# A change to a kernel

A Trainium2 kernel in Tile. Each change is traced through the code before it is run; then its result is given, and at the end why.

## The inputs

The reference program's inputs, by name, type and shape:

~~~text
x: float32 [32, 512, 256]
adj: float32 [512, 512]
L0_gnn_W1: float32 [512, 256]
L0_gnn_b1: float32 [256]
L0_gnn_W2: float32 [256, 1]
L0_gnn_b2: float32 [1]
L0_gnn_Wa: float32 [256, 256]
L0_gnn_ba: float32 [256]
L0_gnn_Wm: float32 [256, 256]
L0_gnn_bm: float32 [256]
L0_gnn_beta1: float32 []
L0_gnn_beta2: float32 []
L0_gnn_beta3: float32 []
L1_gnn_W: float32 [256, 256]
L1_gnn_b: float32 [256]
L2_gnn_W1: float32 [256, 256]
L2_gnn_W2: float32 [256]
L2_gnn_b2: float32 [1]
L2_gnn_bias2: float32 [256]
L3_gnn_W1: float32 [512, 256]
L3_gnn_b1: float32 [256]
L3_gnn_W2: float32 [256, 1]
L3_gnn_b2: float32 [1]
L3_gnn_Wa: float32 [256, 256]
L3_gnn_ba: float32 [256]
L3_gnn_Wm: float32 [256, 256]
L3_gnn_bm: float32 [256]
L3_gnn_beta1: float32 []
L3_gnn_beta2: float32 []
L3_gnn_beta3: float32 []
~~~

## The kernel

This version passes the check below. Parts that the changes do not touch are left out, as marked.

~~~python
from contextlib import ExitStack
import concourse.bass as bass
import concourse.tile as tile
from concourse import mybir
from concourse.masks import make_identity
from concourse._compat import with_exitstack
F32 = mybir.dt.float32
BF16 = mybir.dt.bfloat16
I32 = mybir.dt.int32
AF = mybir.ActivationFunctionType
ALU = mybir.AluOpType
AX = mybir.AxisListType
PSUM = bass.MemoryType.PSUM
P = 128
N = 512
D = 256
NC = N // P
DC = D // P
G = 32
NB = 4
HALF = NC // 2 * P
OWN = 8
PANELS = 2
LINES = PANELS * P
LEAD = 3
LEAD_AT_ENDS = 5
TAIL = 6
CELLS = HALF * N
ITEMS = NC * OWN + 2 * PANELS
SPARE = NC // 2 * OWN * P + LINES
GROUP = NB * D
HELD = 8
def mm(nc, out, pairs):
    for n, (lhsT, rhs) in enumerate(pairs):
        nc.tensor.matmul(out, lhsT, rhs, start=(n == 0), stop=(n == len(pairs) - 1))
class Model:
    def __init__(self, ctx, tc, a):
        nc = self.nc = tc.nc
        self.tc, self.a = tc, a
        const = self.const = ctx.enter_context(tc.tile_pool(name="const", bufs=1))
        self.ident = const.tile([P, P], F32, name="ident")
        make_identity(nc, self.ident)
        self.adj = const.tile([P, NC, N], F32, name="adj")
        for c in range(NC):
            nc.sync.dma_start(self.adj[:, c, :], a["adj"][c * P : (c + 1) * P, :])
        self.g0, self.g3 = self.gnn_first("L0_gnn"), self.gnn_first("L3_gnn")
    def rest(self, temp, psum):
        at = 0
        def raw(shape):
            nonlocal at
            n = shape[-1] * (shape[1] if len(shape) == 3 else 1)
            t = temp[:, at : at + n]
            at += n
            return t.rearrange("p (c d) -> p c d", c=shape[1]) if len(shape) == 3 else t
# ... lines 55 to 61 left out
    def bcast(self, name, n, pool=None):
        t = (pool or self.const).tile([P, n], F32, name=f"bc_{name}")
        self.nc.scalar.dma_start(t, self.a[name].partition_broadcast(P))
        return t
    def load(self, name, shape, view, pool=None):
        t = (pool or self.const).tile(shape, F32, name=f"w_{name}")
        self.nc.scalar.dma_start(t, view)
        return t
    def column(self, name):
        t = self.const.tile([P, DC, 1], F32, name=f"col_{name}")
        self.nc.sync.dma_start(t, self.a[name].rearrange("(c p o) -> p c o", p=P, o=1))
        return t
    def gnn_first(self, L):
# ... lines 75 to 78 left out
        w["W2bc"] = const.tile([P, D], F32, name=f"{L}_W2bc")
        nc.scalar.dma_start(w["W2bc"], a[f"{L}_W2"].rearrange("k o -> (k o)").partition_broadcast(P))
        w["b2"] = self.bcast(f"{L}_b2", 1)
        w["nb2"] = const.tile([P, 1], F32, name=f"{L}_nb2")
        w["bcol"] = const.tile([P, DC, 1], F32, name=f"{L}_bcol")
        if L == "L3_gnn":
            w["bbc"] = const.tile([P, D], F32, name=f"{L}_bbc")
        for key in ("Wa", "Wm"):
            w[key] = const.tile([P, DC, D], F32, name=f"{L}_{key}")
# ... lines 88 to 101 left out
    def gnn_scaled(self, w, beta, biases):
        nc = self.nc
        for key, n in (("Wa", 2), ("Wm", 3)):
            nc.vector.tensor_scalar(w[key], w[key], beta[n], None, ALU.mult)
            col, bc = biases[key]
            if n == 2:
                nc.vector.tensor_scalar(w["bcol"], col, beta[n], None, ALU.mult)
                nc.vector.tensor_scalar(w["bbc"], bc, beta[n], None, ALU.mult)
            else:
                nc.vector.scalar_tensor_tensor(w["bcol"], col, beta[n], w["bcol"], ALU.mult, ALU.add)
                nc.vector.scalar_tensor_tensor(w["bbc"], bc, beta[n], w["bbc"], ALU.mult, ALU.add)
    def others_loads(self, raw):
        nc, a, const = self.nc, self.a, self.const
        self.b_1 = self.column("L1_gnn_b")
        self.w2 = self.column("L2_gnn_W2")
        self.b2 = self.bcast("L2_gnn_b2", 1)
        self.bias2 = self.column("L2_gnn_bias2")
        self.W1_1, self.W1_2 = raw([P, DC, D]), raw([P, DC, D])
        nc.scalar.dma_start(self.W1_1, a["L1_gnn_W"].rearrange("(c p) d -> p c d", p=P))
        nc.scalar.dma_start(self.W1_2, a["L2_gnn_W1"].rearrange("(c p) i -> p c i", p=P))
        self.twob2 = const.tile([P, 1], F32, name="twob2")
        self.WT_1 = const.tile([P, DC, D], F32, name="WT_1")
        self.WT_2 = const.tile([P, DC, D + 1], F32, name="WT_2")
# ... lines 125 to 139 left out
    def adj_turned(self, c, psum):
        pt = psum()
        for r in range(NC):
            self.nc.tensor.transpose(pt[:, r * P : (r + 1) * P], self.adj[:, r, c * P : (c + 1) * P], self.ident)
        return pt
class Counts:
    def __init__(self, ctx, m):
        nc, tc, const = m.nc, m.tc, m.const
        self.lines = const.tile([P, NC], F32, name="lines")
        self.diag = const.tile([P, NC], F32, name="diag")
        self.excess = const.tile([1, 1], I32, name="excess")
        with tc.tile_pool(name="c_sb", bufs=2) as sb, tc.tile_pool(name="c_ps", bufs=1, space=PSUM) as ps:
            ones = sb.tile([P, N], F32, name="c_ones", bufs=1)
            nc.vector.memset(ones, 1.0)
            count = sb.tile([P, NC], F32, name="count", bufs=1)
            there = sb.tile([P, NC], F32, name="c_there", bufs=1)
            for c in range(NC):
                cs, at = slice(c * P, (c + 1) * P), slice(c, c + 1)
                mask = sb.tile([P, N], F32, name="mask")
# ... lines 159 to 161 left out
                junk = sb.tile([P, P], F32, name="djunk")
# ... lines 163 to 168 left out
            pc = ps.tile([1, NC], F32, name="pc")
            nc.tensor.matmul(pc, ones[:, 0:1], self.lines, start=True, stop=True)
            half = sb.tile([1, 2], F32, name="half")
            nc.vector.tensor_reduce(half, pc.rearrange("p (h c) -> p h c", h=2), AX.X, ALU.add)
            most = sb.tile([1, 1], F32, name="most")
            nc.vector.tensor_reduce(most, half, AX.X, ALU.max)
            nc.vector.tensor_scalar(self.excess, most, float(-LINES), None, ALU.add)
def item_of(c, k):
    return c * OWN + k
def panel_of(half, q):
    return NC * OWN + half * PANELS + q
class Edges:
    def __init__(self, m, pool):
        nc = self.nc = m.nc
        self.m = m
        self.iu = pool.tile([P, 2 * PANELS], I32, name="iu")
        self.iv, self.cell = (pool.tile([P, ITEMS], I32, name=n) for n in ("iv", "cell"))
        self.value = pool.tile([P, ITEMS], F32, name="value")
        self.inode = pool.tile([P, 2 * PANELS], I32, name="inode")
# ... lines 188 to 195 left out
        self.order = order
    def value_of(self, j):
        k = self.order.index(j)
        return self.value[:, k : k + 1]
    def half_of(self, j):
        return j // OWN // 2 if j < NC * OWN else (j - NC * OWN) // PANELS
    def build(self, counts, adjT, lists, psum, big, tmp):
        nc, m = self.nc, self.m
        n_small = 1024
        def sheet(n):
            nonlocal n_small
            t = fl[:, n_small : n_small + n]
            n_small += n
            return t
# ... lines 210 to 214 left out
        before = fl[:, 0:P]
        nc.gpsimd.memset(before, 1.0)
        nc.gpsimd.affine_select(before, before, [[1, P]], ALU.is_gt, 0.0, 0, -1)
        line = fl[:, P : P + LINES]
        nc.gpsimd.iota(line, [[1, LINES]], 0, 0, allow_small_or_imprecise_dtypes=True)
        off = fl[:, 384:512]
        nc.vector.tensor_scalar(off, m.ident, -1.0, 1.0, ALU.mult, ALU.add)
        ones = fl[:, 512 : 512 + N]
        nc.vector.memset(ones, 1.0)
        step, halfstep = sheet(OWN), sheet(OWN)
        nc.gpsimd.iota(step, [[1, OWN]], 1, 0, allow_small_or_imprecise_dtypes=True)
        nc.vector.tensor_scalar(halfstep, step, -0.5, None, ALU.add)
        row = sheet(NC)
        nc.gpsimd.iota(row, [[0, 2], [P, 2]], 0, 1, allow_small_or_imprecise_dtypes=True)
# ... lines 229 to 233 left out
        rows = []
        for _ in range(2):
            rows.append(big(F32, 2048).rearrange("p (c a v) -> p c a v", c=2, a=2))
        rows = [rows[c // 2][:, c % 2] for c in range(NC)]
# ... lines 238 to 253 left out
        nc.vector.tensor_tensor(end, pb, counts.lines, ALU.add)
        bf2 = big(BF16, 4096)
        full = bf2[:, 0 : NC * LINES].rearrange("p (c s) -> p c s", c=NC)
        for c in (0, 2, 1, 3):
            at = slice(c, c + 1)
            pr = psum()
            mm(nc, pr, [(maskT[:, r, c * P : (c + 1) * P], upto[:, r, :]) for r in range(NC)])
            nc.vector.tensor_scalar(rows[c][:, 0, :], pr, base[:, at], None, ALU.add)
            nc.sync.dma_start(lists[c * P : (c + 1) * P, :], rows[c].rearrange("p a v -> p (a v)"))
            nc.gpsimd.tensor_scalar(full[:, c, :], line, end[:, at], None, ALU.is_ge)
            yield
        acc, v, there, t = (sheet(NC * OWN) for _ in range(4))
        for c in (0, 2, 1, 3):
            at = slice(c, c + 1)
            js = slice(c * OWN, (c + 1) * OWN)
            target, bias = sheet(OWN), sheet(OWN)
            nc.vector.tensor_scalar(target, step, base[:, at], None, ALU.add)
            nc.vector.tensor_scalar(bias, halfstep, base[:, at], None, ALU.add)
            for k in range(OWN):
                j = slice(c * OWN + k, c * OWN + k + 1)
                junk = bf2[:, 2048 + k % 2 * N :][:, 0:N]
                nc.vector.scalar_tensor_tensor(
                    junk,
                    rows[c][:, 0, :],
                    target[:, k : k + 1],
                    rows[c][:, 1, :],
                    ALU.is_equal,
                    ALU.mult,
                    accum_out=self.value_of(c * OWN + k),
                )
                junk = bf2[:, 3072 + k % 2 * N :][:, 0:N]
                nc.scalar.activation(
                    junk, rows[c][:, 0, :], AF.Sign, bias=bias[:, k : k + 1], scale=-1.0, accum_out=acc[:, j]
                )
                if k % 2:
                    yield
            nc.vector.tensor_scalar(v[:, js], acc[:, js], 0.5, float(N // 2), ALU.mult, ALU.add)
            self.slots(js, v, there, t, row[:, at], spare)
            yield
        js = slice(NC * OWN, ITEMS)
        pu = psum()[:, 0 : 2 * PANELS]
        ones_bf = bf2[:, 1024:1025]
        nc.vector.memset(ones_bf, 1.0)
        for k in range(2 * PANELS):
            h, q = divmod(k, PANELS)
            mm(nc, pu[:, k : k + 1], [(full[:, h * 2 + c, q * P : (q + 1) * P], ones_bf) for c in range(2)])
        u, node, slot, start, sp, v, there, t = (sheet(2 * PANELS) for _ in range(8))
        nc.vector.tensor_scalar(u, pu, float(HALF - 1), None, ALU.min)
        nc.vector.tensor_copy(node, u)
        nc.vector.tensor_scalar(node[:, PANELS:], u[:, PANELS:], float(HALF), None, ALU.add)
        inode = self.inode
        nc.vector.tensor_copy(inode, node)
        nc.vector.tensor_scalar(self.iu, node, 2.0, None, ALU.mult)
        nc.gpsimd.iota(slot, [[0, 2], [P, PANELS]], 0, 1, allow_small_or_imprecise_dtypes=True)
        nc.vector.tensor_scalar(start, u, float(N), None, ALU.mult)
        nc.vector.tensor_scalar(sp, slot, float(CELLS + NC // 2 * OWN * P), None, ALU.add)
        nc.vector.tensor_scalar(t, slot, 1.0, None, ALU.add)
        yield
        gots = []
        for k in range(2 * PANELS):
            gots.append(tmp.tile([P, 2 * N], F32, name=f"got{k}", tag=("h1", "hT1", "mhT0", "hWa0")[k]))
            index = bass.IndirectOffsetOnAxis(ap=inode[:, k : k + 1], axis=0)
            nc.gpsimd.indirect_dma_start(out=gots[k], out_offset=None, in_=lists, in_offset=index)
        yield
        for k in range(2 * PANELS):
            at = slice(k, k + 1)
            rank, adj = gots[k][:, 0:N], gots[k][:, N:]
            junk = bf2[:, 2048 + k % 2 * N :][:, 0:N]
            nc.vector.scalar_tensor_tensor(
                junk, rank, t[:, at], adj, ALU.is_equal, ALU.mult, accum_out=self.value_of(NC * OWN + k)
            )
            nc.vector.scalar_tensor_tensor(junk, rank, slot[:, at], ones, ALU.is_le, ALU.mult, accum_out=v[:, at])
            yield
        self.slots(js, v, there, t, start, sp, 0)
        yield
    def slots(self, js, v, there, t, start, spare, off=None):
        nc = self.nc
        at = js if off is None else slice(off, off + js.stop - js.start)
        v, there, t, spare = v[:, at], there[:, at], t[:, at], spare[:, at]
        nc.vector.tensor_scalar(there, v, float(N), None, ALU.is_lt)
        nc.vector.tensor_scalar(v, v, float(N - 1), None, ALU.min)
        nc.vector.tensor_scalar(self.iv[:, js], v, 2.0, 1.0, ALU.mult, ALU.add)
        if off is None:
            nc.vector.scalar_tensor_tensor(t, v, start, spare, ALU.add, ALU.subtract)
        else:
            nc.vector.tensor_tensor(t, v, start, ALU.add)
            nc.vector.tensor_tensor(t, t, spare, ALU.subtract)
        nc.vector.tensor_tensor(t, t, there, ALU.mult)
        nc.vector.tensor_tensor(self.cell[:, js], t, spare, ALU.add)
class Group:
    def __init__(self, sp, w, name):
        self.w = w
        self.table = sp.dram.tile([2 * N, GROUP], F32, name=f"table_{name}")
        self.cells = sp.cells[name[0]]
        self.s = sp.grp.tile([P, ITEMS, NB], F32, name=f"s{name[0]}")
        self.self_s = sp.grp.tile([P, NC, NB], F32, name=f"self_s{name[0]}")
def by_two(t, n=2):
    return t.rearrange("p (c d) -> p c d", c=n)
class Sparse:
    def __init__(self, ctx, m, counts, xr, outr, B):
        self.m, self.nc, self.tc, self.counts = m, m.nc, m.tc, counts
        tc = m.tc
        self.xr, self.outr = xr, outr
        pool = lambda n, b, **k: ctx.enter_context(tc.tile_pool(name=n, bufs=b, **k))
        self.dram = pool("dram", 1, space=bass.MemoryType.DRAM)
        self.cells = {
            k: [self.dram.tile([CELLS + SPARE, NB], F32, name=f"cells_{k}{q}") for q in range(2)] for k in "03"
        }
        self.lists = self.dram.tile([N, 2 * N], F32, name="lists")
        self.x2s = self.dram.tile([B, P, NC, D], F32, name="x2s")
        self.xT, self.x2T = (self.dram.tile([B, P, DC, N], F32, name=n) for n in ("xT", "x2T"))
        self.e = Edges(m, pool("edges", 1))
        self.adjT = pool("adjT1", 1).tile([P, NC, N], F32, name="adjT")
        self.grp = pool("grp", 2)
        self.act, self.small, self.gath = pool("act", 1), pool("small", 2), pool("gath", 5)
        self.ps = pool("ps", 7, space=PSUM)
        self.ps_f1 = pool("ps_f1", 1, space=PSUM)
        self.later, self.bigs, self.given, self.marks = None, 0, None, {}
    def psum(self):
        return self.ps.tile([P, N], F32, name="pst", tag="pst")
    def weave(self, streams):
        order = []
        for k, (_, times, _) in enumerate(streams):
            order += [(at, k, j) for j, at in enumerate(times)]
        due, running = [], set()
        def run(k, j):
            g, times = streams[k][:2]
            room = next(g, None)
            if j == len(times) - 1:
                for _ in g:
                    raise AssertionError("more pieces than told")
            return room
        def fill(upto):
            while len(due) > upto:
                run(*due.pop(0))
        for _, k, j in sorted(order):
# ... lines 390 to 406 left out
    def last_of(self, engine):
        for i in reversed(self.nc.cur_bb.bb.instructions):
            if i.engine == engine:
                return i.name
    def mark(self):
        for engine, names in self.marks.items():
            names.append(self.last_of(engine))
    def behind(self, ins):
        names = self.marks.setdefault(ins.ins.engine, [])
        if len(names) > 1 and names[-2]:
            order = mybir.DependencyInfo(mybir.DependencyClass.NoSync, mybir.DependencyReason.DATA)
            self.tc.add_manual_dep(ins.ins, names[-2], order, reason="behind the middle stage")
    def big(self, dtype, n, layer=None):
        self.bigs += 1
        if layer is None:
            layer = 3 if self.bigs <= NC else 0
        return self.act.tile([P, n], dtype, name="big", tag=f"SA{layer}", bufs=NC)
    def setup(self):
        for w in (self.m.g0, self.m.g3):
            self.nc.vector.tensor_scalar(w["nb2"], w["b2"], -1.0, None, ALU.mult)
        self.zero = self.act.tile([P, GROUP], F32, name="zero", tag="hWa3")
        self.nc.gpsimd.memset(self.zero, 0.0)
        edges = self.built = self.e.build(self.counts, self.adjT, self.lists, self.psum, self.big, self.act)
        for _ in range(NC):
            next(edges)
            yield
        self.rest = self.m.rest(self.big(F32, 2048), self.psum)
# ... lines 434 to 436 left out
        for _ in range(NC + 2 * (OWN // 2 + 1)):
            next(edges)
            yield
    def zeros_behind(self):
        self.zeros(self.cells["3"])
        yield
    def zeros(self, cells):
        for c in cells:
            flat = c[0:CELLS, :].rearrange("(q p a) b -> q p (a b)", q=4, p=P)
            for q in range(4):
                self.nc.sync.dma_start(flat[q], self.zero)
    def setup_behind(self):
        yield from self.built
    def setup_rest(self):
        yield from self.rest
    def turned(self, h, name, tag=None):
        nc = self.nc
        hT = self.act.tile([P, DC, N], F32, name=name, tag=tag or name)
        for c in range(DC):
            pt = self.psum()
            for r in range(NC):
                nc.tensor.transpose(pt[:, r * P : (r + 1) * P], h[:, r, c * P : (c + 1) * P], self.m.ident)
            nc.scalar.copy(hT[:, c, :], pt)
        return hT
    def pre(self, g, b, hT):
        nc, w = self.nc, g.w
        rows = g.table.rearrange("(c p k) (b d) -> p c k b d", p=P, k=2, b=NB)
        for c in range(NC):
            cs = slice(c * P, (c + 1) * P)
            if c % 2 == 0:
                two = [self.psum() for _ in range(2)]
                for k, pp in enumerate(two):
                    ks = slice((c + k) * P, (c + k + 1) * P)
                    nc.tensor.matmul(pp, hT[:, 0, ks], w["W1"][:, 0::DC, :], start=True, stop=False)
            pp = two[c % 2]
            nc.tensor.matmul(pp, hT[:, 1, cs], w["W1"][:, 1::DC, :], start=False, stop=True)
            puv = self.small.tile([P, 2, D], F32, name="puv", bufs=3)
            nc.vector.tensor_tensor(puv[:, 0, :], pp[:, 0:D], w["b1bc"], ALU.add)
            nc.scalar.copy(puv[:, 1, :], pp[:, D:])
            both = self.small.tile([P, D], F32, name="both", bufs=1)
            nc.vector.tensor_tensor(both, pp[:, D:], puv[:, 0, :], ALU.add)
            nc.vector.scalar_tensor_tensor(
                both, both, 0.0, w["W2bc"], ALU.max, ALU.mult, accum_out=g.self_s[:, c, b : b + 1]
            )
            self.settle()
            self.later = lambda c=c, puv=puv: nc.sync.dma_start(rows[:, c, :, b, :], puv)
            yield
    def settle(self):
        if self.later:
            self.later()
        self.later = None
    def exp_of(self, w, t):
        self.behind(self.nc.scalar.activation(t, t, AF.Exp, bias=w["nb2"], scale=-1.0))
    def sigmoid_of(self, t):
        self.behind(self.nc.vector.tensor_scalar(t, t, 1.0, None, ALU.add))
        self.nc.vector.reciprocal(t, t)
    def put(self, g, half, at, s):
        self.nc.gpsimd.indirect_dma_start(
            out=g.cells[half], out_offset=bass.IndirectOffsetOnAxis(ap=at, axis=0), in_=s, in_offset=None
        )
    def fetch(self, rows, g, at):
        self.nc.gpsimd.indirect_dma_start(
            out=rows, out_offset=None, in_=g.table, in_offset=bass.IndirectOffsetOnAxis(ap=at, axis=0)
        )
    def edges(self, g, spare=()):
        nc, e, w = self.nc, self.e, g.w
        flat = "p c b -> p (c b)"
# ... lines 504 to 507 left out
        mine = {}
        places = g.table.rearrange("(c p k) n -> c k p n", p=P, k=2)
        def own_1():
            self.sigmoid_of(own)
            diag = self.counts.diag.unsqueeze(2).to_broadcast([P, NC, NB])
            nc.vector.tensor_tensor(g.self_s, g.self_s, diag, ALU.mult)
            for q in range(2):
                diagonal = g.cells[q][q * HALF : q * HALF + HALF * (N + 1), :]
                diagonal = diagonal.rearrange("(c p a) b -> p c a b", p=P, a=N + 1)[:, :, 0, :]
                nc.sync.dma_start(diagonal, g.self_s[:, 2 * q : 2 * q + 2, :])
        def run_1(ks):
            self.sigmoid_of(g.s[:, ks, :].rearrange(flat))
            value = e.value[:, ks].unsqueeze(2).to_broadcast([P, ks.stop - ks.start, NB])
            nc.vector.tensor_tensor(g.s[:, ks, :], g.s[:, ks, :], value, ALU.mult)
            for k in range(ks.start, ks.stop):
                j = e.order[k]
                ready.append((e.half_of(j), e.cell[:, j : j + 1], g.s[:, k, :]))
        def fetch(n):
            j = e.order[n]
            c = j // OWN
            if c >= NC or c not in mine:
                t = self.gath.tile([P, GROUP], F32, name="mine", bufs=3)
# ... lines 530 to 536 left out
            if tag := tags[n % len(tags)]:
                rows = self.act.tile([P, GROUP], F32, name="rows_more", tag=tag)
            else:
                rows = self.gath.tile([P, GROUP], F32, name="rows")
            self.fetch(rows, g, e.iv[:, j : j + 1])
            fetched[n] = rows, t
        def put():
            at = next((n for n, r in enumerate(ready) if r[0] != self.half), 0)
            if ready:
                r = ready.pop(at)
                self.half = r[0]
                self.put(g, *r)
        def sums(k, rows):
            for b in range(NB):
                part = rows[:, b * D : (b + 1) * D]
                self.behind(nc.scalar.activation(part, part, AF.Identity, accum_out=g.s[:, k, b : b + 1]))
# ... lines 553 to 589 left out
        for _, f in todo:
            f()
        for _ in range(TAIL - 1):
# ... lines 593 to 597 left out
    def load(self, g, layer):
        tiles = []
        for c in range(NC):
            t = self.act.tile([P, N, NB], F32, name=f"SA{layer}", bufs=NC)
            cells = g.cells[c // 2][c % 2 * P * N : (c % 2 + 1) * P * N, :]
            self.nc.gpsimd.dma_start(t.rearrange("p v b -> p (v b)"), cells.rearrange("(p v) b -> p (v b)", p=P))
            tiles.append(t)
        return tiles
    def hWa(self, g, hT, layer, hWa=None):
        nc, w = self.nc, g.w
        if hWa is None:
            hWa = self.act.tile([P, NC, D], F32, name=f"hWa{layer}")
        for c in range(0, NC, 2):
            pp = self.psum()
            for k in range(2):
                cs = slice((c + k) * P, (c + k + 1) * P)
                mm(nc, pp[:, k * D : (k + 1) * D], [(hT[:, d, cs], w["Wa"][:, d, :]) for d in range(DC)])
            nc.scalar.copy(hWa[:, c : c + 2, :], by_two(pp))
            yield hWa
    def mhT(self, h, hT, layer, mhT=None):
        nc = self.nc
        if mhT is None:
            mhT = self.act.tile([P, DC, N], F32, name=f"mhT{layer}")
        for c in range(DC):
            pm = self.psum()
            mm(nc, pm, [(h[:, r, c * P : (c + 1) * P], self.m.adj[:, r, :]) for r in range(NC)])
            nc.vector.tensor_tensor(mhT[:, c, :], pm, hT[:, c, :], ALU.mult)
            yield mhT
    def first(self, g, i):
        def load(b):
            h = self.act.tile([P, NC, D], F32, name="h0", tag="h", bufs=2)
            self.nc.sync.dma_start(h, self.xr[i + b])
            return h
        h = load(0)
        for b in range(NB):
            ahead = load(b + 1) if b < NB - 1 else None
            hT = self.turned(h, "hT0", "hT")
            yield
            self.nc.scalar.dma_start(self.xT[i + b], hT)
            yield from self.pre(g, b, hT)
            h = ahead
        self.settle()
    def middle_before(self, g0, i):
        self.given = []
        for b in range(NB):
            h, hT = self.fresh(i + b)
            hT = hT()
            both = self.big(F32, 2048, 3).rearrange("p (k n) -> p k n", k=2)
            hWa = both[:, 0, :].rearrange("p (c d) -> p c d", c=NC)
            mhT = both[:, 1, :].rearrange("p (c n) -> p c n", c=DC)
            for _ in self.hWa(g0, hT, 0, hWa):
                yield
            for _ in self.mhT(h, hT, 0, mhT):
                yield
            self.given.append((hWa, mhT))
    def middle(self, g0, g3, i):
        SA = self.load(g0, 0)
        given, self.given = self.given, None
        h, hT = self.fresh(i, given)
        hT = hT()
        hWa = None
        if not given:
            for hWa in self.hWa(g0, hT, 0):
                yield
        flat = self.flat(SA, 0)
        for b in range(NB):
            keep = [h, hT, hWa, flat]
            yield from self.middle_one(g0, g3, b, i + b, SA, keep, given)
            h, hT, hWa, flat = keep
        self.settle()
    def flat(self, SA, b):
        flat = self.act.tile([P, NC, N], F32, name="flat", tag="eT")
        for r in range(NC):
            self.nc.scalar.copy(flat[:, r, :], SA[r][:, :, b])
        return flat
    def fresh(self, i, given=None):
        h = None
        if not given:
            h = self.act.tile([P, NC, D], F32, name="h1")
            self.nc.sync.dma_start(h, self.xr[i])
        def turned():
            hT = self.act.tile([P, DC, N], F32, name="hT1")
            self.nc.sync.dma_start(hT, self.xT[i])
            return hT
        return h, turned
    def middle_one(self, g0, g3, b, i, SA, keep, given):
        nc, m, w = self.nc, self.m, g0.w
        act, small, psum = self.act, self.small, self.psum
        h, hT, hWa, flat = keep
        if given:
            hWa, mhT = given[b]
        else:
            for mhT in self.mhT(h, hT, 0):
                yield
        zT = hT
        sums = []
        for c in range(DC):
            cs = slice(c * P, (c + 1) * P)
            pz = psum()
            for r in range(NC):
                nc.tensor.matmul(pz, hWa[:, r, cs], flat[:, r, :], start=(r == 0), stop=False)
            sums.append(pz)
            yield
        for c, pz in enumerate(sums):
            cs = slice(c * P, (c + 1) * P)
            nc.scalar.activation(zT[:, c, :], hT[:, c, :], AF.Identity, bias=w["bcol"][:, c, :], scale=w["beta1"])
            for d in range(DC):
# ... lines 705 to 710 left out
        zW = act.tile([P, NC, D], F32, name="zW", tag="hWa0")
# ... lines 712 to 723 left out
        yT = act.tile([P, DC, N], F32, name="yT")
# ... lines 725 to 730 left out
        feats = act.tile([P, NC, D + 1], F32, name="feats", tag="mhT0")
        eT = act.tile([P, NC, N], F32, name="eT")
# ... lines 733 to 749 left out
        fcol = small.tile([P, NC, 1], F32, name="fcol", bufs=1)
        nc.vector.tensor_scalar(fcol, feats[:, :, D : D + 1], m.twob2, None, ALU.add)
        f1 = self.ps_f1.tile([P, N], F32, name="f1")
# ... lines 753 to 757 left out
        for ic in range(NC):
            cols = small.tile([P, 4], F32, name="cols", bufs=4)
            mn, total, rs = (cols[:, k : k + 1] for k in range(3))
            ex = small.tile([P, N], F32, name="ex", bufs=4)
# ... lines 762 to 789 left out
        for c in range(0, NC, 2):
# ... lines 791 to 795 left out
            x2 = small.tile([P, 2, D], F32, name="x2", tag="ex", bufs=4)
            nc.scalar.copy(x2, by_two(pt))
            nc.scalar.dma_start(self.x2s[i][:, c : c + 2, :], x2)
            yield
    def put_back(self, eT, ic, ex):
        nc = self.nc
        pt = self.psum()
        for jc in range(NC):
            js = slice(jc * P, (jc + 1) * P)
            nc.tensor.transpose(pt[:, js], ex[:, js], self.m.ident)
        nc.scalar.copy(eT[:, :, ic * P : (ic + 1) * P], by_two(pt, NC))
    def x2_of(self, i):
        h = self.act.tile([P, NC, D], F32, name="h3", tag="h", bufs=2)
        self.nc.sync.dma_start(h, self.x2s[i])
        return h
    def x2T_of(self, i):
        hT = self.act.tile([P, DC, N], F32, name="hT3", tag="hT")
        self.nc.sync.dma_start(hT, self.x2T[i])
        return hT
    def last_before(self, g, i):
        self.ends = []
        for b in range(NB):
            h, hT = self.x2_of(i + b), self.x2T_of(i + b)
            both = self.big(F32, 2048, 0).rearrange("p (k n) -> p k n", k=2)
            hWa = both[:, 0, :].rearrange("p (c d) -> p c d", c=NC)
            mhT = both[:, 1, :].rearrange("p (c n) -> p c n", c=DC)
            for _ in self.hWa(g, hT, 3, hWa):
                yield
            for _ in self.mhT(h, hT, 3, mhT):
                yield
            self.ends.append((hWa, mhT))
    def last_behind(self, g, i):
        ahead = [self.x2_of(i), self.x2_of(i + 1)]
        SA = self.load(g, 3)
        for b in range(NB):
            o = ahead.pop(0)
            yield from self.sums(g, b, o, o, SA, *self.ends[b])
            self.nc.sync.dma_start(self.outr[i + b], o)
            if b < NB - 2:
                ahead.append(self.x2_of(i + b + 2))
    def sums(self, g, b, h, o, SA, hWa, mhT):
        nc, w = self.nc, g.w
        bias = w["bbc"].unsqueeze(1).to_broadcast([P, 2, D])
# ... lines 839 to 861 left out
    def last(self, g, i):
        nc = self.nc
        h, hT = self.x2_of(i), self.x2T_of(i)
        SA = self.load(g, 3)
        ahead = self.x2_of(i + 1)
        done = None
        for b in range(NB):
            for hWa in self.hWa(g, hT, 3):
                yield
            if done is not None:
                nc.sync.dma_start(self.outr[i + b - 1], done)
                if b < NB - 1:
                    ahead = self.x2_of(i + b + 1)
            for mhT in self.mhT(h, hT, 3):
                yield
            if b < NB - 1:
                hT = self.x2T_of(i + b + 1)
            yield from self.sums(g, b, h, h, SA, hWa, mhT)
            done, h = h, ahead
        nc.sync.dma_start(self.outr[i + NB - 1], done)
def even(n):
    return [1.0] * n
FIRST, LAST, AHEAD, BEHIND = even(NB * 5 + 1), even(NB * 8 + 1), even(NB * 4 + 1), even(NB * 4 + 1)
def spread(shares, a, b):
    times, at = [], 0.0
    for share in shares:
        times.append(a + (b - a) * at / sum(shares))
        at += share
    return times
def edge_times(ahead, a, b, behind, lead=LEAD):
    step = (b - a) / ITEMS
    first = [ahead + j * min(step, (a - ahead) / lead) for j in range(lead)]
    return first + spread(even(ITEMS), a, b) + spread(even(TAIL), b, behind)
def middle_shares(given):
    hWa = [] if given else [1.7, 1.7]
    shares = list(hWa)
    for b in range(NB):
        more = hWa if b < NB - 1 else []
        shares += [] if given else [2.8, 2.8]
        shares += [3.4, 3.4, 1.0, 2.7]
        shares += [1.7, 3.4, 2.8, 4.5] + [0.9] * NC
        shares += [0.4, 0.4, 0.4, 1.0, 0.4, 1.0] + more + [1.5, 1.5]
        shares += [2.8, 4.5] + [0.4] * NC + [0.5, 0.5]
    return shares + [0.1]
@with_exitstack
def sparse_path(ctx, m, counts, xr, outr, B):
    sp = Sparse(ctx, m, counts, xr, outr, B)
    last = B // NB - 1
    streams = [
        (sp.setup(), spread(even(NC + 1 + NC + 2 * (OWN // 2 + 1) + 1), -0.40, -0.295), ""),
        (sp.setup_behind(), spread(even(2 * (OWN // 2 + 1) + 2 * PANELS + 4), -0.285, -0.16), ""),
        (sp.setup_rest(), spread(even(7), -0.26, -0.20), ""),
        (sp.zeros_behind(), spread(even(2), 0.15, 0.2), ""),
    ]
    for t in range(last + 1):
        g0, g3 = Group(sp, m.g0, f"0_{t}"), Group(sp, m.g3, f"3_{t}")
        start, end = (max(0.0, k - 0.47) for k in (t, t + 1))
        if t == 0:
            first = spread(FIRST, -0.385, -0.30)
            edges0 = edge_times(-0.292, -0.27, -0.03, -0.02, LEAD_AT_ENDS)
        elif t == 1:
            first = spread(FIRST, -0.28, -0.06)
            edges0 = edge_times(0.02, 0.07, start - 0.06, start - 0.04)
        else:
            first = spread(FIRST, start - 0.86, start - 0.6)
            edges0 = edge_times(start - 0.552, start - 0.505, start - 0.06, start - 0.04)
        edges3 = edge_times(end + 0.003, end + 0.05, end + 0.48, end + 0.54)
        behind = end + 0.56, end + 1.13
        if t == last - 1:
            edges3 = edge_times(end + 0.003, end + 0.05, end + 0.46, end + 0.5)
            behind = end + 0.7, end + 1.06
        if t == last:
            end -= 0.2
            edges3 = edge_times(end + 0.003, end + 0.02, end + 0.45, end + 0.46, LEAD_AT_ENDS)
            behind = end + 0.29, end + 0.45
        streams += [
            (sp.first(g0, t * NB), first, "fill"),
            (sp.edges(g0, ("yT", "mhT3") if t == 0 else ()), edges0, ""),
            (sp.middle(g0, g3, t * NB), spread(middle_shares(t == 0), start, end), "main"),
            (sp.edges(g3, ("yT", "h1", "hT1") if t == last else ()), edges3, "free"),
        ]
        if t == 0:
            streams.append((sp.middle_before(g0, 0), spread(AHEAD, -0.15, -0.03), ""))
        if t < last:
            streams.append((sp.last(g3, t * NB), spread(LAST, *behind), "fill"))
        else:
            streams.append((sp.last_before(g3, t * NB), spread(AHEAD, *behind), ""))
            streams.append((sp.last_behind(g3, t * NB), spread(BEHIND, end + 0.5, end + 0.6), ""))
    sp.weave(streams)
@with_exitstack
def dense_path(ctx, m, xr, outr, B):
    nc, tc, a = m.nc, m.tc, m.a
    keep = ctx.enter_context(tc.tile_pool(name="keep", bufs=1))
    act = ctx.enter_context(tc.tile_pool(name="dact", bufs=1))
    hidp = ctx.enter_context(tc.tile_pool(name="hid", bufs=4))
    small = ctx.enter_context(tc.tile_pool(name="dsmall", bufs=2))
    ps_s = ctx.enter_context(tc.tile_pool(name="ps_s", bufs=2, space=PSUM))
    ps = ctx.enter_context(tc.tile_pool(name="dps", bufs=5, space=PSUM))
    def psum(n=N):
        t = ps.tile([P, N], F32, name="dpst", tag="dpst")
        return t[:, 0:n]
    q_bc = keep.tile([P, DC, P], F32, name="q_bc")
    ones_row = keep.tile([1, P], F32, name="ones_row")
    nc.vector.memset(ones_row, 1.0)
    for _ in m.rest(keep.tile([P, 2048], F32, name="raw"), psum):
# ... lines 967 to 969 left out
    adjT = keep.tile([P, NC, N], F32, name="adjT")
# ... lines 971 to 973 left out
    for w in (m.g0, m.g3):
        w = dict(w)
        L = w["L"]
        slide = keep.tile([P, DC, 2 * G - 1], F32, name=f"{L}_slide")
        nc.vector.memset(slide, 0.0)
        w2 = keep.tile([P, DC, 1], F32, name=f"{L}_w2")
# ... lines 980 to 982 left out
        b1 = keep.tile([P, DC, 1], F32, name=f"{L}_b1c")
# ... lines 984 to 986 left out
    g0, g3 = weights
    b_1 = keep.tile([1, D], F32, name="row_b_1")
    nc.gpsimd.dma_start(b_1, a["L1_gnn_b"].partition_broadcast(1))
    bias2 = keep.tile([P, D], F32, name="bc_bias2")
    nc.gpsimd.dma_start(bias2, a["L2_gnn_bias2"].partition_broadcast(P))
    def transposed(src, name):
        t = act.tile([P, DC, N], F32, name=name, tag="srcT", bufs=2)
        for c in range(DC):
            pt = psum()
            for r in range(NC):
                nc.tensor.transpose(pt[:, r * P : (r + 1) * P], src[:, r, c * P : (c + 1) * P], m.ident)
            nc.vector.tensor_copy(t[:, c, :], pt)
        return t
    def gnn(h, w, dest):
        hT = transposed(h, "dhT")
        puT = act.tile([P, DC, N], F32, name="puT")
        pvT = act.tile([P, DC, N], F32, name="pvT")
# ... lines 1004 to 1011 left out
        mT = act.tile([P, DC, N], F32, name="mT")
# ... lines 1013 to 1016 left out
        SA = act.tile([P, NC, N], F32, name="dSA")
        turn = 0
        for uc in range(NC):
            s = ps_s.tile([P, N], F32, name="ds")
            for t in range(G):
                for kc in range(DC):
                    hid = hidp.tile([P, P // G, N], F32, name="hid")
# ... lines 1024 to 1041 left out
        aT = act.tile([P, DC, N], F32, name="aT")
# ... lines 1043 to 1057 left out
    def layer1(z):
        msgT = act.tile([P, DC, N], F32, name="msgT")
# ... lines 1060 to 1063 left out
        y = act.tile([P, NC, D], F32, name="y")
# ... lines 1065 to 1073 left out
    def layer2(y):
        yT = transposed(y, "dyT")
        f1 = act.tile([P, N], F32, name="df1")
# ... lines 1077 to 1079 left out
        feats = act.tile([P, NC, D + 1], F32, name="dfeats")
        fcol = act.tile([P, NC, 1], F32, name="dfcol")
        yb = act.tile([P, NC, D], F32, name="dyb")
# ... lines 1083 to 1089 left out
        o = act.tile([P, NC, D], F32, name="dx2")
        for ic in range(NC):
            t = small.tile([P, N], F32, name="dlogit")
            nc.vector.tensor_scalar(t, f1, fcol[:, ic, :], None, ALU.add)
            l = small.tile([P, N], F32, name="dleaky")
            nc.vector.scalar_tensor_tensor(l, t, 0.01, t, ALU.mult, ALU.max)
            nc.vector.tensor_tensor(l, l, m.adj[:, ic, :], ALU.add)
            mx = small.tile([P, 1], F32, name="dmx")
            nc.vector.tensor_reduce(mx, l, AX.X, ALU.max)
            nmx = small.tile([P, 1], F32, name="dnmx")
            nc.vector.tensor_scalar(nmx, mx, -1.0, None, ALU.mult)
            ex = small.tile([P, N], F32, name="dex")
# ... lines 1102 to 1106 left out
            eT = small.tile([P, N], F32, name="deT")
# ... lines 1108 to 1110 left out
            rs = small.tile([P, 1], F32, name="drs")
# ... lines 1112 to 1114 left out
    with tc.For_i(0, B, 1) as i:
        h = act.tile([P, NC, D], F32, name="dh")
        nc.sync.dma_start(h, xr[bass.ds(i, 1)].rearrange("b p c d -> p (b c) d"))
        z = act.tile([P, NC, D], F32, name="dz")
        gnn(h, g0, lambda vc: z[:, vc, :])
        x2 = layer2(layer1(z))
        o = act.tile([P, NC, D], F32, name="do")
# ... lines 1122 to 1124 left out
def adj_seq_kernel(ctx: ExitStack, tc: tile.TileContext, a: dict, out: bass.AP):
    nc = tc.nc
    x = a["x"]
    B = x.shape[0]
    xr = x.rearrange("b (c p) d -> b p c d", p=P)
# ... lines 1130 to 1137 left out
_GNN = ["W1", "b1", "W2", "b2", "Wa", "ba", "Wm", "bm", "beta1", "beta2", "beta3"]
_INS = (
# ... lines 1140 to 1144 left out
_OUT = ((32, 512, 256), "float32")
def kernel(**inputs):
# ... lines 1147 to 1153 left out
    for name in _INS:
        v = _np.ascontiguousarray(_np.atleast_1d(inputs[name]))
        arrays[f"in_{name}_dram"] = v
        args[name] = nc.dram_tensor(f"in_{name}_dram", v.shape, _mybir.dt.from_np(v.dtype), kind="ExternalInput").ap()
    shape, dtype = _OUT
    out = nc.dram_tensor("out_0_dram", shape, _mybir.dt.from_np(_np.dtype(dtype)), kind="ExternalOutput").ap()
# ... lines 1160 to 1164 left out
~~~

## The check

Each version is built for the chip and then run in the instruction-level simulator with its race detector on. The run must end, and the outputs must be finite and agree with the reference within bounds. A version can fail by a data race, a semaphore race, a deadlock, NaN or inf, wrong values, a read of memory that it has not written, or a refusal by the build. The simulator fills memory that was never written with NaN and refuses most reads of bytes that still belong to an earlier tile. Tile gives a tile its slot at its first write; tiles of one tag take their slots in the order in which the code first writes them, while other ready work may be reordered; a deadlock over slots is found when the kernel is built. The race detector takes semaphore waits and drains, with what follows from them, as order. Queue order serves between TensorE's matmuls and transposes, except in the row-tile case below; on another engine it does not order a compute instruction's write after an earlier compute instruction's read, whatever the distance. It also counts as data races, when nothing orders them, two engines on one PSUM bank and 32-partition quadrant, reads included; two matmuls from different row tiles of one tiling mode into one bank and quadrant; and two Pool instructions in which different Q7 cores both read or both write the same 16 partitions, the cores being counted from each operand's start partition. A wait on an engine's compute instruction covers its earlier compute instructions. Most reads of SBUF or PSUM bytes last written under another tensor's name are refused, padding included.

## Change 1, to the kernel above

~~~diff
--- before.py
+++ after.py
@@ -264,6 +264,35 @@
             yield
         acc, v, there, t = (sheet(NC * OWN) for _ in range(4))
         for c in (0, 2, 1, 3):
+            if c == 1:
+                pu = psum()[:, 0 : 2 * PANELS]
+                ones_bf = bf2[:, 1024:1025]
+                nc.vector.memset(ones_bf, 1.0)
+                for k in range(2 * PANELS):
+                    h, q = divmod(k, PANELS)
+                    mm(nc, pu[:, k : k + 1], [(full[:, h * 2 + c, q * P : (q + 1) * P], ones_bf) for c in range(2)])
+                u, node, slot, start, sp, vp, therep, tp = (sheet(2 * PANELS) for _ in range(8))
+                nc.vector.tensor_scalar(u, pu, float(HALF - 1), None, ALU.min)
+                nc.vector.tensor_copy(node, u)
+                nc.vector.tensor_scalar(node[:, PANELS:], u[:, PANELS:], float(HALF), None, ALU.add)
+                inode = self.inode
+                nc.vector.tensor_copy(inode, node)
+                nc.vector.tensor_scalar(self.iu, node, 2.0, None, ALU.mult)
+                nc.gpsimd.iota(slot, [[0, 2], [P, PANELS]], 0, 1, allow_small_or_imprecise_dtypes=True)
+                nc.vector.tensor_scalar(start, u, float(N), None, ALU.mult)
+                nc.vector.tensor_scalar(sp, slot, float(CELLS + NC // 2 * OWN * P), None, ALU.add)
+                nc.vector.tensor_scalar(tp, slot, 1.0, None, ALU.add)
+                yield
+                gots = []
+                two = tmp.tile([P, 2, 2 * N], F32, name="got", tag="eT")
+                for k in range(2 * PANELS):
+                    if k < 2:
+                        gots.append(two[:, k, :])
+                    else:
+                        gots.append(tmp.tile([P, 2 * N], F32, name=f"got{k}", tag=("h1", "hT1")[k - 2]))
+                    index = bass.IndirectOffsetOnAxis(ap=inode[:, k : k + 1], axis=0)
+                    nc.gpsimd.indirect_dma_start(out=gots[k], out_offset=None, in_=lists, in_offset=index)
+                yield
             at = slice(c, c + 1)
             js = slice(c * OWN, (c + 1) * OWN)
             target, bias = sheet(OWN), sheet(OWN)
@@ -290,41 +319,16 @@
             nc.vector.tensor_scalar(v[:, js], acc[:, js], 0.5, float(N // 2), ALU.mult, ALU.add)
             self.slots(js, v, there, t, row[:, at], spare)
             yield
-        js = slice(NC * OWN, ITEMS)
-        pu = psum()[:, 0 : 2 * PANELS]
-        ones_bf = bf2[:, 1024:1025]
-        nc.vector.memset(ones_bf, 1.0)
-        for k in range(2 * PANELS):
-            h, q = divmod(k, PANELS)
-            mm(nc, pu[:, k : k + 1], [(full[:, h * 2 + c, q * P : (q + 1) * P], ones_bf) for c in range(2)])
-        u, node, slot, start, sp, v, there, t = (sheet(2 * PANELS) for _ in range(8))
-        nc.vector.tensor_scalar(u, pu, float(HALF - 1), None, ALU.min)
-        nc.vector.tensor_copy(node, u)
-        nc.vector.tensor_scalar(node[:, PANELS:], u[:, PANELS:], float(HALF), None, ALU.add)
-        inode = self.inode
-        nc.vector.tensor_copy(inode, node)
-        nc.vector.tensor_scalar(self.iu, node, 2.0, None, ALU.mult)
-        nc.gpsimd.iota(slot, [[0, 2], [P, PANELS]], 0, 1, allow_small_or_imprecise_dtypes=True)
-        nc.vector.tensor_scalar(start, u, float(N), None, ALU.mult)
-        nc.vector.tensor_scalar(sp, slot, float(CELLS + NC // 2 * OWN * P), None, ALU.add)
-        nc.vector.tensor_scalar(t, slot, 1.0, None, ALU.add)
-        yield
-        gots = []
-        for k in range(2 * PANELS):
-            gots.append(tmp.tile([P, 2 * N], F32, name=f"got{k}", tag=("h1", "hT1", "mhT0", "hWa0")[k]))
-            index = bass.IndirectOffsetOnAxis(ap=inode[:, k : k + 1], axis=0)
-            nc.gpsimd.indirect_dma_start(out=gots[k], out_offset=None, in_=lists, in_offset=index)
-        yield
         for k in range(2 * PANELS):
             at = slice(k, k + 1)
             rank, adj = gots[k][:, 0:N], gots[k][:, N:]
             junk = bf2[:, 2048 + k % 2 * N :][:, 0:N]
             nc.vector.scalar_tensor_tensor(
-                junk, rank, t[:, at], adj, ALU.is_equal, ALU.mult, accum_out=self.value_of(NC * OWN + k)
+                junk, rank, tp[:, at], adj, ALU.is_equal, ALU.mult, accum_out=self.value_of(NC * OWN + k)
             )
-            nc.vector.scalar_tensor_tensor(junk, rank, slot[:, at], ones, ALU.is_le, ALU.mult, accum_out=v[:, at])
-            yield
-        self.slots(js, v, there, t, start, sp, 0)
+            nc.vector.scalar_tensor_tensor(junk, rank, slot[:, at], ones, ALU.is_le, ALU.mult, accum_out=vp[:, at])
+            yield
+        self.slots(slice(NC * OWN, ITEMS), vp, therep, tp, start, sp, 0)
         yield
     def slots(self, js, v, there, t, start, spare, off=None):
         nc = self.nc
@@ -362,6 +366,7 @@
         self.lists = self.dram.tile([N, 2 * N], F32, name="lists")
         self.x2s = self.dram.tile([B, P, NC, D], F32, name="x2s")
         self.xT, self.x2T = (self.dram.tile([B, P, DC, N], F32, name=n) for n in ("xT", "x2T"))
+        self.mhTs = self.dram.tile([B, P, DC, N], F32, name="mhTs")
         self.e = Edges(m, pool("edges", 1))
         self.adjT = pool("adjT1", 1).tile([P, NC, N], F32, name="adjT")
         self.grp = pool("grp", 2)
@@ -438,13 +443,14 @@
             next(edges)
             yield
     def zeros_behind(self):
+        self.behind(self.nc.vector.memset(self.zero, 0.0))
         self.zeros(self.cells["3"])
         yield
     def zeros(self, cells):
         for c in cells:
             flat = c[0:CELLS, :].rearrange("(q p a) b -> q p (a b)", q=4, p=P)
             for q in range(4):
-                self.nc.sync.dma_start(flat[q], self.zero)
+                self.nc.gpsimd.dma_start(flat[q], self.zero)
     def setup_behind(self):
         yield from self.built
     def setup_rest(self):
@@ -634,14 +640,19 @@
             hT = self.turned(h, "hT0", "hT")
             yield
             self.nc.scalar.dma_start(self.xT[i + b], hT)
+            if i > 0:
+                for mhT in self.mhT(h, hT, 3):
+                    yield
+                self.nc.sync.dma_start(self.mhTs[i + b], mhT)
             yield from self.pre(g, b, hT)
             h = ahead
         self.settle()
     def middle_before(self, g0, i):
         self.given = []
         for b in range(NB):
-            h, hT = self.fresh(i + b)
-            hT = hT()
+            h = self.act.tile([P, NC, D], F32, name="h1")
+            self.nc.sync.dma_start(h, self.xr[i + b])
+            hT = self.fresh(i + b, True)[1]()
             both = self.big(F32, 2048, 3).rearrange("p (k n) -> p k n", k=2)
             hWa = both[:, 0, :].rearrange("p (c d) -> p c d", c=NC)
             mhT = both[:, 1, :].rearrange("p (c n) -> p c n", c=DC)
@@ -653,7 +664,7 @@
     def middle(self, g0, g3, i):
         SA = self.load(g0, 0)
         given, self.given = self.given, None
-        h, hT = self.fresh(i, given)
+        mhT, hT = self.fresh(i, given)
         hT = hT()
         hWa = None
         if not given:
@@ -661,9 +672,9 @@
                 yield
         flat = self.flat(SA, 0)
         for b in range(NB):
-            keep = [h, hT, hWa, flat]
+            keep = [mhT, hT, hWa, flat]
             yield from self.middle_one(g0, g3, b, i + b, SA, keep, given)
-            h, hT, hWa, flat = keep
+            mhT, hT, hWa, flat = keep
         self.settle()
     def flat(self, SA, b):
         flat = self.act.tile([P, NC, N], F32, name="flat", tag="eT")
@@ -671,24 +682,21 @@
             self.nc.scalar.copy(flat[:, r, :], SA[r][:, :, b])
         return flat
     def fresh(self, i, given=None):
-        h = None
+        mhT = None
         if not given:
-            h = self.act.tile([P, NC, D], F32, name="h1")
-            self.nc.sync.dma_start(h, self.xr[i])
+            mhT = self.act.tile([P, DC, N], F32, name="mhT1", tag="h1")
+            self.nc.sync.dma_start(mhT, self.mhTs[i])
         def turned():
             hT = self.act.tile([P, DC, N], F32, name="hT1")
             self.nc.sync.dma_start(hT, self.xT[i])
             return hT
-        return h, turned
+        return mhT, turned
     def middle_one(self, g0, g3, b, i, SA, keep, given):
         nc, m, w = self.nc, self.m, g0.w
         act, small, psum = self.act, self.small, self.psum
-        h, hT, hWa, flat = keep
+        mhT, hT, hWa, flat = keep
         if given:
             hWa, mhT = given[b]
-        else:
-            for mhT in self.mhT(h, hT, 0):
-                yield
         zT = hT
         sums = []
         for c in range(DC):
@@ -881,7 +889,7 @@
         nc.sync.dma_start(self.outr[i + NB - 1], done)
 def even(n):
     return [1.0] * n
-FIRST, LAST, AHEAD, BEHIND = even(NB * 5 + 1), even(NB * 8 + 1), even(NB * 4 + 1), even(NB * 4 + 1)
+FIRST, LAST, AHEAD, BEHIND = even(NB * 7 + 1), even(NB * 8 + 1), even(NB * 4 + 1), even(NB * 4 + 1)
 def spread(shares, a, b):
     times, at = [], 0.0
     for share in shares:
@@ -897,7 +905,6 @@
     shares = list(hWa)
     for b in range(NB):
         more = hWa if b < NB - 1 else []
-        shares += [] if given else [2.8, 2.8]
         shares += [3.4, 3.4, 1.0, 2.7]
         shares += [1.7, 3.4, 2.8, 4.5] + [0.9] * NC
         shares += [0.4, 0.4, 0.4, 1.0, 0.4, 1.0] + more + [1.5, 1.5]
@@ -917,13 +924,15 @@
         g0, g3 = Group(sp, m.g0, f"0_{t}"), Group(sp, m.g3, f"3_{t}")
         start, end = (max(0.0, k - 0.47) for k in (t, t + 1))
         if t == 0:
-            first = spread(FIRST, -0.385, -0.30)
+            first = spread(even(NB * 5 + 1), -0.385, -0.30)
             edges0 = edge_times(-0.292, -0.27, -0.03, -0.02, LEAD_AT_ENDS)
         elif t == 1:
             first = spread(FIRST, -0.28, -0.06)
             edges0 = edge_times(0.02, 0.07, start - 0.06, start - 0.04)
         else:
             first = spread(FIRST, start - 0.86, start - 0.6)
+        if t == 2:
+            first = spread(FIRST, 0.1, 0.45)
             edges0 = edge_times(start - 0.552, start - 0.505, start - 0.06, start - 0.04)
         edges3 = edge_times(end + 0.003, end + 0.05, end + 0.48, end + 0.54)
         behind = end + 0.56, end + 1.13
@@ -936,7 +945,7 @@
             behind = end + 0.29, end + 0.45
         streams += [
             (sp.first(g0, t * NB), first, "fill"),
-            (sp.edges(g0, ("yT", "mhT3") if t == 0 else ()), edges0, ""),
+            (sp.edges(g0, ("yT", "mhT0", "hWa0") if t == 0 else ()), edges0, ""),
             (sp.middle(g0, g3, t * NB), spread(middle_shares(t == 0), start, end), "main"),
             (sp.edges(g3, ("yT", "h1", "hT1") if t == last else ()), edges3, "free"),
         ]
~~~

### Trace

**Step 1. The diff in order.**
- `build`: the panel block (pu, `u`..`tp`, four list gathers) moves to the start of trip `c == 1`. The gathers now use tags `eT`, `h1`, `hT1`.
- `build` tail: `vp`, `therep`, `tp` replace `v`, `there`, `t`.
- `Sparse.__init__`: new DRAM tile `mhTs`.
- `zeros_behind`: a VectorE memset of `self.zero`. `zeros` now issues from GpSimd.
- `first`: for `i > 0`, `mhT(h, hT, 3)` and a store to `mhTs`.
- `middle_before`: own load of `h1`. `fresh` now loads `mhT1` under tag `h1`.
- `middle`, `middle_one`: `mhT` is carried in `keep`, and the product is no longer computed there.
- `FIRST`, `middle_shares`: new piece counts.
- `sparse_path`: t = 0 has its own `first` times. A new `if t == 2:` follows the `else`, with `edges0` under it. Edge tags for t = 0 change.

**Step 2. Piece counts of the panel move.**
`setup` takes 4 pieces, then 4 + 2·5 = 14. The build's visible tail gives 5 pieces for each c (4 odd k, plus one after `slots`). `setup` therefore ends after c = 0 and 2. What is left is 2 (moved block) + 5 + 5 + 4 + 1 = 17, plus exhaustion, which makes 18. The stream is told `2 * (OWN // 2 + 1) + 2 * PANELS + 4` = 10 + 4 + 4 = 18, so the count agrees.

**Step 3. Are the moved operands written in time?**
`full[:, c, :]` and `rows[c]` are complete for all four c in the preceding loop, and `lists` is stored there too. `ones_bf` is column 1024 of `bf2`; `full` occupies 0..1023 and the junk starts at 2048. No overlap arises. Sheets come from the same total: 8·4 elements, now taken earlier. `v`, `there` and `t` stay the wide sheets for c = 1 and 3, because the new names are `vp`, `therep`, `tp`. The comprehension's `c` has its own scope. Closed.

**Step 4. The gather tiles.**
`two` is [P, 2, 1024], 2048 fp32, the size of `eT` [P, 4, 512]. `got2` and `got3` are 1024 each, as `h1` and `hT1` are. Their last reads end at -0.16, while `middle_before` asks for `h1` from -0.15. Code order therefore puts the reads before the next tiles of those tags.

**Step 5. `mhTs`.**
`first` stores `mhT` [P, DC, N] for i > 0, which covers t ≥ 1. `middle` for t = 0 has `given` and reads none. For t = 1, `first` ends at -0.06 and the middle starts at 0.53, so the write comes first in code. For t = 2, `first` runs 0.1..0.45 and the middle from 1.53. For t = 3, `first` runs 1.67..1.93 and the middle from 2.53. The load in `fresh` has its writer. The prefetch inside `middle_one` is partly left out.

**Step 6. Counts of `first` and `middle`.**
For i > 0, each b yields 1 + 2 + 4 = 7, so 28 + 1 matches `NB * 7 + 1`. For t = 0 it is 5·4 + 1, also matched. `middle_shares` loses two entries per b, as the two mhT yields go.

**Step 7. The zeros.**
`self.zero` has tag `hWa3`. Its next user is `last` for t = 0, from 0.53 + 0.56 = 1.09, after 0.2. A VectorE memset of fp32 SBUF is legal, and a GpSimd DMA from SBUF to DRAM is legal. Tile supplies the wait between them.

**Step 8. The schedule of `edges0`, trip by trip.**
The question is which value `edges0` has for each t. B = 32 and NB = 4 give t = 0..7.
- t = 0 and t = 1 set it in their own branches.
- t = 2: `else` sets `first`. Then `if t == 2:` sets `first` again and `edges0 = edge_times(start - 0.552, start - 0.505, start - 0.06, start - 0.04)` with start = 1.53: 0.978, 1.025, 1.47, 1.49.
- t = 3: `else` sets only `first = spread(FIRST, 1.67, 1.93)`. The `if` is false, so `edges0` remains t = 2's list.
- t = 7: the same again. `first` is 5.67..5.93 and `edges0` is still 0.978..1.49.

Six streams `sp.edges(g0, ...)`, for t = 2..7, therefore share one set of times. `for _, k, j in sorted(order)` interleaves them by stream index. Part of `weave` is left out, but its printed sort uses these times, and these streams have kind `""`, not "fill".

**Step 9. What the early streams read.**
For t = 3, `fetch` gathers `in_=g.table` of `table_0_3`, from about 0.978. Its only printed writer is `pre`, through `rows[:, c, :, b, :]`, inside `first` at 1.67 or later. `self_s` is likewise filled by `pre`. The code thus traces reads of the table before any write of it. Tile's dependencies follow the traced order, so the later write waits on the earlier read and not the other way round. Values can no longer be right for t ≥ 3.

**Step 10. What the early streams hold.**
`g.s` has tag `s0` and `self.grp = pool("grp", 2)` gives it two slots. Groups 0 and 1 are done by then (edges of t = 1 end at 0.49). Groups 2 and 3 take the two slots. Group 4's first write, `accum_out=g.s[:, k, b : b + 1]` in `sums`, must wait until group 2's `s` is released, after the last `put` of its 36 items.

`rows` comes from `gath` with 5 slots, assigned in code order. First round: t2, t3, t4, t5, t6, then t7 and t2's next. The `rows` of t2 and t3 can be summed and freed. Those of t4, t5, t6 and t7 cannot, because their sums go to an `s` with no slot. After the first round four of the five slots are held, and in the second round t4's next `rows` takes the fifth. Group 2 still needs `rows` for most of its 36 items (`spare` is empty for t > 0). It waits on slots held by groups 4..7, which wait on group 2's `s`. The cycle closes whatever other ready work is reordered.

**Step 11. Remaining place.**
The t = 0 edges now use `mhT0` and `hWa0` instead of `mhT3`. This frees `mhT3` for `first` of t = 1 at -0.28. Middle use of those tags starts at 0.06 or later for t = 0, after the edges end. Nothing else is found there.

**Step 12. Weighing.**
The stale `edges0` for t ≥ 3 is certain on every schedule. It has two effects: tables read before they are written, and a slot cycle over `s0` and `rows`. The slot cycle is found at build, before the simulator could see unwritten bytes. A table read with no earlier write could be reported instead if the builder or simulator meets it first. The forecast is a deadlock over slots, with the unwritten read as the runner-up.

Verdict before the run: it deadlocks (chance of passing: 3 in 100).

### Result

The version deadlocked.

~~~text
DeadlockException: Deadlock detected!
Tile mine_9386 (needed by I-9387, InstDMACopy from kernel.py::537) is waiting for a slot of tag 'mine' (without tag= or offset=, a tile's tag is its name) of pool 'gath' (bufs=3); all of that tag's slots are held by mine_9368, mine_9374, mine_9380.
Tile s0_5365 (needed by I-9533, InstTensorScalarPtr from kernel.py::586) is waiting for a slot of tag 's0' (without tag= or offset=, a tile's tag is its name) of pool 'grp' (bufs=2); all of that tag's slots are held by s0_5353, s0_5359.
Tile self_s0_5372 (needed by I-9736, InstActivation from kernel.py::495) is waiting for a slot of tag 'self_s0' (without tag= or offset=, a tile's tag is its name) of pool 'grp' (bufs=2); all of that tag's slots are held by self_s0_5360, self_s0_5366.
Tile rows_9440 (needed by I-9443, InstDMACopy from kernel.py::504) is waiting for a slot of tag 'rows' (without tag= or offset=, a tile's tag is its name) of pool 'gath' (bufs=5); all of that tag's slots are held by rows_9382, rows_9388, rows_9394, rows_9400, rows_9436.
Tile mhT1_13347 (needed by I-13348, InstDMACopy from kernel.py::688) is waiting for a slot of tag 'h1' of pool 'act' (bufs=1); all of that tag's slots are held by mhT1_13250.
Tile hT1_13463 (needed by I-13464, InstDMACopy from kernel.py::691) is waiting for a slot of tag 'hT1' (without tag= or offset=, a tile's tag is its name) of pool 'act' (bufs=1); all of that tag's slots are held by hT1_13252.
Tile h0_13551 (needed by I-13552, InstDMACopy from kernel.py::635) is waiting for a slot of tag 'h' of pool 'act' (bufs=2); all of that tag's slots are held by h0_13549, h3_12770.
If the tiles on a line above must be live at the same time, raise bufs= for their tag or give some of them another tag.
  line 1169, in kernel: with _tile.TileContext(nc) as tc:
~~~

## Trying a fix

Steps 8 to 10 found it: `edges0` goes stale for t ≥ 3. The message shows their cycle: s0_5365 waits on s0_5353 and s0_5359, and rows_9440 on five held `rows`. It adds mine_9386, waiting on all three `mine` slots. The `else` branch needs its `edges0` back.

~~~diff
--- before.py
+++ after.py
@@ -932,7 +932,7 @@
         else:
             first = spread(FIRST, start - 0.86, start - 0.6)
+            edges0 = edge_times(start - 0.552, start - 0.505, start - 0.06, start - 0.04)
         if t == 2:
             first = spread(FIRST, 0.1, 0.45)
-            edges0 = edge_times(start - 0.552, start - 0.505, start - 0.06, start - 0.04)
         edges3 = edge_times(end + 0.003, end + 0.05, end + 0.48, end + 0.54)
         behind = end + 0.56, end + 1.13
~~~

Each t ≥ 3 again gets edge times after its own `first`: for t = 3, 1.67 to 1.93, then 1.978 onward. Tables are written before they are gathered, and the edge streams no longer pile up. The early `first` of t = 2 stays, between 0.1 and 0.45. The remaining risk lies in left-out lines: the prefetch under tag `h1`, the item order against the moved panel pieces, and how `weave` places fills. The printed counts agree, so a pass is likely. Chance of passing: 86 in 100.

The patched version passed the check.

The pass confirms that the stale `edges0` caused the deadlock, and no second fault shows behind it. The patched version was not run on a chip. The patch cures the fault: it adds no order and gives up no part of the change, since t = 2 keeps its early `first`. The forecast guesses at left-out lines for the prefetch, the item order and `weave`; the pass bears it out without showing those lines.

## Why change 1 failed

The rule is that Tile hands out slots of one tag in the order in which the code first writes them. A tile may wait for a slot, but the build deadlocks when the release of every holder depends, through other waits, on the waiting tile. The order of the slots, and that such a deadlock is found at build, come from the check's text. Before the change, the `else` gave every t ≥ 2 its own `edges0` beside its own `first`, which kept the groups' edge streams apart.

On a chip. The build stops while the instructions are being ordered, so no program exists and nothing reaches a chip.

The trace in hindsight. Step 8 decided it, with the stale `edges0`; step 10 carried it to the slots. Step 10 is false in "Group 4's first write, `accum_out=g.s[:, k, b : b + 1]` in `sums`": the message gives I-9533, an InstTensorScalarPtr outside `sums`, in left-out lines of `edges`. The cycle stands all the same, though that step missed `mine` with 3 slots and `self_s0` with 2, both of which the message names. Step 11's "0.06 or later" is a guess over left-out yields. If `zW` follows the shares 3.4, 3.4, 1.0, 2.7, that is 10.5 of 172.1, about 0.03, still after the edges end at -0.02. Step 9's early table read is a second effect of the same stale list, and the patched version lacks it. The result settles that the slot cycle comes first.

To carry over. When a new `if` is put after an `else` in a loop that builds schedules, check every name assigned below it for each trip: one left at an earlier trip's value can pile several streams onto the same few slots.
